# Modulated multi-head attention followed by a top-two mixture of experts

A Trainium2 kernel in raw Bass, and a series of changes to it. Each change is traced through the code, then its result is given.

`over_stages` runs 18 stages. In stage b the scores of batch b are formed while the front of batch b + 1, the second half of the attention of batch b - 1 and the tail of batch b - 2 are interleaved over 16 steps `r`. The tensor engine forms each score block twice: `pass_a` feeds `maxima` on the vector engine, and `pass_b` feeds `exps` on the scalar engine, whose result `values` multiplies with `Vt`. The GPSIMD engine splits `q`, `k` and the maxima into three bfloat16 parts, and the sync engine moves data through DRAM in one fixed order of calls. The shared `misc` buffer is handed round in the order of `misc_table`, with `s_misc_full` and `s_misc_read` counting fills and reads. Every engine runs its own list in order, so a kernel is free of deadlock only when those lists and all the semaphore counts agree.

## The inputs

The reference program's inputs, by name, type and shape:

~~~text
L0_attn_x: float32 [16, 512, 128]
L0_attn_Wq: float32 [128, 128]
L0_attn_Wk: float32 [128, 128]
L0_attn_Wv: float32 [128, 128]
L0_ffn_w1: float32 [8, 128, 256]
L0_ffn_b1: float32 [8, 256]
L0_ffn_w2: float32 [8, 128, 256]
L0_ffn_b2: float32 [8, 256]
L0_ffn_w3: float32 [8, 256, 128]
L0_ffn_b3: float32 [8, 128]
L0_ffn_gate_w: float32 [128, 8]
L0_c: float32 [16, 128]
L0_wmod: float32 [128, 768]
~~~

## The kernel

This version passes the check below. Parts that the changes do not touch are left out, as marked.

~~~python
from contextlib import ExitStack
import numpy as np
import concourse.bass as bass
from concourse import mybir
F32 = mybir.dt.float32
BF16 = mybir.dt.bfloat16
U32 = mybir.dt.uint32
I32 = mybir.dt.int32
ALU = mybir.AluOpType
ACT = mybir.ActivationFunctionType
AX_X = mybir.AxisListType.X
P = 128
NB, S, D = 16, 512, 128
HEADS, DK = 16, 8
G = D // DK
TOK = S // HEADS
PARTS = 3
ROWS = PARTS * PARTS * DK
MROW = 96
QUADS = 16
STEPS = 4 * QUADS
LAG = 9
TT = S // P
E, HID = 8, 256
HC = HID // P
EPS = 1e-5
DMA = 16
def misc_uses(b):
    uses = [
        (1, "max_rows", b - 1, 3), (2, "x_turn", b + 1, 0), (3, "q", b + 1, 0), (4, "mean", b - 2, 0),
        (5, "max_rows", b, 0), (6, "k", b + 1, 0), (7, "v", b + 1, 0), (8, "var", b - 2, 0),
        (9, "max_rows", b, 1), (11, "z_turn", b - 2, 0), (13, "max_rows", b, 2),
    ]
    return [u for u in uses if 0 <= u[2] < NB]
def misc_table():
    order = [("x_turn", 0, 0), ("q", 0, 0), ("k", 0, 0), ("v", 0, 0)]
    for b in range(NB + 2):
        order += [u[1:] for u in misc_uses(b)]
    return {u: n for n, u in enumerate(order)}
MISC = misc_table()
MISC_PER_STAGE = len(misc_uses(5))
def misc_index(what, b, g=0):
    if isinstance(b, int):
        return MISC[(what, b, g)]
    return (b - 5) * MISC_PER_STAGE + MISC[(what, 5, g)]
def build(nc, x, wqT, wkT, wvT, w1, b1T, w2, b2T, w3, b3, gate_w, cT, wmod, out):
    ctx = ExitStack()
    with ctx:
        def sb(name, shape, dt=F32):
            return ctx.enter_context(nc.sbuf_tensor(name, shape, dt))
        def sem(name):
            return ctx.enter_context(nc.semaphore(name))
        def dram(name, shape, dt=F32):
            return nc.dram_tensor(name, shape, dt, kind="Internal").ap()
        q_dram = dram("q_dram", [PARTS, DK, G, S], BF16)
        k_dram = dram("k_dram", [PARTS, DK, G, S], BF16)
        v_dram = dram("v_dram", [S, D])
        h_dram = dram("h_dram", [NB, D, S])
        o_dram = dram("o_dram", [2, 2 * DK, G, S])
        x2_dram = dram("x2_dram", [NB, S, D])
        gb_dram = dram("gb_dram", [NB, D])
        ident = sb("ident", [P, P])
        ident_bf = sb("ident_bf", [P, P], BF16)
        mean_mat = sb("mean_mat", [P, P])
        neg_half = sb("neg_half", [P, TT])
        iota8 = sb("iota8", [P, E])
        wq_sb = sb("wq_sb", [P, D])
        wk_sb = sb("wk_sb", [P, D])
        wv_sb = sb("wv_sb", [P, D])
        w1_sb = sb("w1_sb", [P, E, HID])
        w2_sb = sb("w2_sb", [P, E, HID])
# ... lines 72 to 86 left out
        k_land = sb("k_land", [P, G, S], BF16)
        v_land = sb("v_land", [P, HEADS * 4, DK])
        Vt = sb("Vt", [P, 2, HEADS * 4, 2 * DK])
        probs = sb("probs", [P, 8, S])
        x_in = sb("x_in", [P, TT, D])
# ... lines 92 to 98 left out
        q_f = sb("q_f", [P, S])
        k_f = sb("k_f", [P, S])
        v_f = sb("v_f", [P, TT, D])
        q_rest = sb("q_rest", [P, S])
        k_rest = sb("k_rest", [P, S])
        q_parts = sb("q_parts", [P, PARTS, S], BF16)
        k_parts = sb("k_parts", [P, PARTS, S], BF16)
        neg_max = sb("neg_max", [P, 2, 16])
        max_rest = sb("max_rest", [P, 16])
        max_parts = sb("max_parts", [P, PARTS, 16], BF16)
        max_rows = sb("max_rows", [PARTS * 16, P], BF16)
        o_sb = sb("o_sb", [P, 2, S])
        num_den = sb("num_den", [P, 2, S])
        h_back = sb("h_back", [P, S])
        x_back = sb("x_back", [P, TT, D])
        den_inv = sb("den_inv", [P, S])
        attn = sb("attn", [P, S])
        y = sb("y", [P, S])
        y_stats = sb("y_stats", [P, 6])
        y_mv = sb("y_mv", [P, 2])
        y_mean = sb("y_mean", [P, 1])
        y_dev = sb("y_dev", [P, 1])
        y_dev2 = sb("y_dev2", [P, 1])
        y_sq = sb("y_sq", [P, 1])
        y_ve = sb("y_ve", [P, 1])
# ... lines 124 to 153 left out
        bank = [ctx.enter_context(nc.psum_tensor(f"bank{i}", [P, S], F32)) for i in range(8)]
# ... lines 155 to 192 left out
        s_v_loaded = sem("s_v_loaded")
        s_a = sem("s_a")
        s_max = sem("s_max")
        s_split_max = [sem(f"s_split_max{i}") for i in range(4)]
        s_max_moved = sem("s_max_moved")
        s_b = sem("s_b")
        s_exp = sem("s_exp")
        s_pv = sem("s_pv")
        s_o = sem("s_o")
        s_o_stored = [sem(f"s_o_stored{i}") for i in range(2)]
        s_back = sem("s_back")
        s_x_back = sem("s_x_back")
        s_den_inv = sem("s_den_inv")
        s_attn = sem("s_attn")
        s_y = sem("s_y")
        s_y_stats = sem("s_y_stats")
        s_y_mv = sem("s_y_mv")
        s_y_dev = sem("s_y_dev")
        s_y_dev2 = sem("s_y_dev2")
        s_y_sq = sem("s_y_sq")
        s_y_rstd = sem("s_y_rstd")
        s_y_scale = sem("s_y_scale")
        s_y_shift = sem("s_y_shift")
        s_z = sem("s_z")
        s_x2_stored = sem("s_x2_stored")
# ... lines 218 to 242 left out
        def over_stages(eng, stage):
            stage(0, 0)
            stage(1, 1)
            with eng.Fori(1, NB // 2 - 1, 1) as i:
                stage(2 * i, 0)
                stage(2 * i + 1, 1)
            for b in range(NB - 2, NB + 2):
                stage(b, b % 2)
        def has(b, first, last):
            return not isinstance(b, int) or first <= b <= last
        def later(b, n=1):
            return not isinstance(b, int) or b >= n
        N_CONST = 11
        def wait_apart(eng, semaphore, value):
            if isinstance(value, bass.RuntimeValue):
                value = eng.to_reg(value)
            eng.wait_ge(s_const, N_CONST)
            eng.wait_ge(semaphore, value)
        @block.sync
        def _(sp):
# ... lines 263 to 267 left out
            def x_load(b):
                if later(b):
                    wait_apart(sp, s_x_norm, b)
                sp.dma_start(x_in[:], x[b].rearrange("(t p) c -> p t c", p=P)).then_inc(s_x_in, DMA)
# ... lines 272 to 286 left out
            def q_load(b):
                if later(b):
                    wait_apart(sp, s_q_relaid, 8 * b)
                sp.wait_ge(s_q_stored, (b + 1) * PARTS * DMA)
                for i in range(PARTS):
                    row = i * PARTS * DK
                    sp.dma_start(q_land[row:row + PARTS * DK],
                                 q_dram[i:i + 1].rearrange("i d g s -> i d (g s)").broadcast_to([PARTS, DK, G * S]))\
                        .then_inc(s_q_landed, DMA)
            def k_load(b):
                if later(b):
                    wait_apart(sp, s_k_relaid, 4 * b)
                sp.wait_ge(s_k_stored, (b + 1) * PARTS * DMA)
                for i in range(PARTS):
                    row = i * PARTS * DK
                    sp.dma_start(k_land[row:row + PARTS * DK], k_dram.rearrange("j d g s -> (j d) g s"))\
                        .then_inc(s_k_landed, DMA)
            def v_load(b):
                if later(b):
                    wait_apart(sp, s_v_relaid, b)
                sp.wait_ge(s_v_stored, (b + 1) * DMA)
                for g in range(4):
                    sp.dma_start(
                        v_land[32 * g:32 * g + TOK].rearrange("p (n i) d -> p n (i d)", n=HEADS),
                        v_dram.rearrange("(n p) (g w) -> g p n w", p=TOK, g=4)[g]).then_inc(s_v_loaded, DMA)
            def max_move(b, par, g):
                sp.wait_ge(s_misc_read, misc_index("max_rows", b, g) + 1)
                for i in range(PARTS):
                    sp.dma_start(Qt[par][MROW + i:MROW + i + 1, 4 * g:4 * g + 4]
                                 .rearrange("o h (c p) -> o (h c) p", p=P), max_rows[16 * i:16 * i + 16])\
                        .then_inc(s_max_moved, DMA)
            def o_store(b, par, g):
                sp.wait_ge(s_o, 4 * b + g + 1)
                for h in range(4):
                    sp.dma_start(
                        o_dram[par, :, :, P * g + TOK * h:P * g + TOK * h + TOK],
                        o_sb[32 * h:32 * h + 2 * DK, g % 2, :].rearrange("d (g s) -> d g s", s=TOK))\
                        .then_inc(s_o_stored[g % 2], DMA)
            def back_load(b, par):
                for i in range(2):
                    sp.wait_ge(s_o_stored[i], (b + 1) * 8 * DMA)
                if later(b):
                    sp.wait_ge(s_y, b)
                for w in range(2):
                    sp.dma_start(num_den[:, w], o_dram[par, w * DK:w * DK + DK].rearrange("d g s -> g d s"))\
                        .then_inc(s_back, DMA)
                wait_apart(sp, s_h_stored, (b + 1) * DMA)
                sp.dma_start(h_back[:], h_dram[b]).then_inc(s_back, DMA)
            def x_back_load(b):
                if later(b):
                    wait_apart(sp, s_misc_read, misc_index("z_turn", b - 1) + 1)
                sp.dma_start(x_back[:], x[b].rearrange("(t p) c -> p t c", p=P)).then_inc(s_x_back, DMA)
            def x2_store(b):
                wait_apart(sp, s_misc_read, misc_index("z_turn", b) + 1)
                sp.dma_start(x2_dram[b].rearrange("(t p) c -> p t c", p=P), x2_out[:]).then_inc(s_x2_stored, DMA)
            def stage(b, par):
                if has(b, 1, NB):
                    max_move(b - 1, 1 - par, 3)
                    o_store(b - 1, 1 - par, 1)
                if has(b, 0, NB - 2):
                    front_store(b + 1, "x_turn")
                if has(b, 0, NB - 3):
                    x_load(b + 2)
                if has(b, 0, NB - 1):
                    max_move(b, par, 0)
                if has(b, 2, NB + 1):
                    x_back_load(b - 2)
                if has(b, 1, NB):
                    o_store(b - 1, 1 - par, 2)
                if has(b, 0, NB - 2):
                    front_store(b + 1, "q")
                    q_load(b + 1)
                    front_store(b + 1, "v")
                    front_store(b + 1, "k")
                if has(b, 0, NB - 1):
                    max_move(b, par, 1)
                if has(b, 0, NB - 2):
                    k_load(b + 1)
                if has(b, 1, NB):
                    o_store(b - 1, 1 - par, 3)
                if has(b, 0, NB - 2):
                    v_load(b + 1)
                if has(b, 1, NB):
                    back_load(b - 1, 1 - par)
                if has(b, 2, NB + 1):
                    x2_store(b - 2)
                if has(b, 0, NB - 1):
                    max_move(b, par, 2)
                    o_store(b, par, 0)
            x_load(0)
            for dst, src in (
                (w1_sb[:], w1.rearrange("e i h -> i e h")), (w2_sb[:], w2.rearrange("e i h -> i e h")),
                (b1_sb[:], b1T.rearrange("(c p) e -> p c e", p=P)),
                (b2_sb[:], b2T.rearrange("(c p) e -> p c e", p=P)),
            ):
                sp.dma_start(dst, src).then_inc(s_expert_w, DMA)
            for c in range(HC):
                sp.dma_start(w3_sb[:, :, c], w3[:, c * P:(c + 1) * P].rearrange("e p d -> p e d")).then_inc(s_expert_w, DMA)
            sp.wait_ge(s_const, N_CONST)
            for t in range(TT):
                sp.dma_start(b3_sb[32 * t:32 * t + E, t], b3).then_inc(s_expert_w, DMA)
            front_store(0, "x_turn")
# ... lines 389 to 397 left out
            def f_load(b, par):
                if later(b, 2):
                    wait_apart(sp, s_fin, b - 1)
                sp.dma_start(x2[:, par], x2_dram[b].rearrange("(t p) c -> p t c", p=P)).then_inc(s_x2[par], DMA)
                sp.dma_start(gb_all[:, par], gb_dram[bass.ds(b, 1)].broadcast_to([P, D])).then_inc(s_x2[par], DMA)
            def f_store(b, par):
                wait_apart(sp, s_fin, b + 1)
                sp.dma_start(out[b].rearrange("(t p) c -> p t c", p=P), y_out[:, par]).then_inc(s_out[par], DMA)
# ... lines 406 to 420 left out
        def _(pool):
# ... lines 422 to 435 left out
            def split(src, rest, parts, done, k):
                pool.tensor_copy(parts[:, 0], src).then_inc(done[0], 1)
                pool.wait_ge(done[0], k + 1)
                pool.tensor_tensor(rest, src, parts[:, 0], ALU.subtract).then_inc(done[1], 1)
                wait_apart(pool, done[1], k + 1)
                pool.tensor_copy(parts[:, 1], rest).then_inc(done[2], 1)
                pool.wait_ge(done[2], k + 1)
                pool.tensor_tensor(parts[:, 2], rest, parts[:, 1], ALU.subtract).then_inc(done[3], 1)
            def split_q(b):
                wait_apart(pool, s_misc_read, misc_index("q", b) + 1)
                if later(b):
                    wait_apart(pool, s_q_stored, b * PARTS * DMA)
                split(q_f[:], q_rest[:], q_parts, s_split_q, b)
            def split_k(b):
                wait_apart(pool, s_misc_read, misc_index("k", b) + 1)
                if later(b):
                    wait_apart(pool, s_k_stored, b * PARTS * DMA)
                split(k_f[:], k_rest[:], k_parts, s_split_k, b)
            def split_max(b, g):
                gg = 4 * b + g
                pool.wait_ge(s_max, (gg + 1) * 16)
                if g or later(b):
                    pb, pg = (b, g - 1) if g else (b - 1, 3)
                    wait_apart(pool, s_misc_full, misc_index("max_rows", pb, pg) + 1)
                split(neg_max[:, g % 2], max_rest[:], max_parts, s_split_max, gg)
            def relay_k(b, par, g):
                wait_apart(pool, s_k_landed, (b + 1) * PARTS * DMA)
                if g == 0 and later(b, 2):
                    wait_apart(pool, s_b, (b - 1) * STEPS)
                pool.tensor_copy(
# ... lines 466 to 469 left out
            def relay_v(b, par):
                wait_apart(pool, s_v_loaded, (b + 1) * 4 * DMA)
                if later(b, 2):
                    wait_apart(pool, s_pv, (b - 1) * QUADS)
                pool.tensor_copy(Vt[:, par, :, 0:DK], v_land[:]).then_inc(s_v_relaid, 1)
            def x_power(b):
                pool.wait_ge(s_x_ve, b + 1)
                pool.tensor_tensor(x_rstd[:], x_ve[:], neg_half[:], ALU.pow).then_inc(s_x_rstd, 1)
            def y_power(b):
                pool.wait_ge(s_misc_read, misc_index("var", b) + 1)
                pool.tensor_tensor(y_rstd[:], y_ve[:], neg_half[:, 0:1], ALU.pow).then_inc(s_y_rstd, 1)
            def add_h(b):
                pool.wait_ge(s_den_inv, b + 1)
                pool.tensor_tensor(attn[:], num_den[:, 0], den_inv[:], ALU.mult).then_inc(s_attn, 1)
                pool.wait_ge(s_attn, b + 1)
                if later(b):
                    pool.wait_ge(s_z, b)
                pool.tensor_tensor(y[:], attn[:], h_back[:], ALU.add).then_inc(s_y, 1)
            def stage(b, par):
                if has(b, 1, NB):
                    split_max(b - 1, 3)
                if has(b, 0, NB - 2):
                    x_power(b + 1)
                if has(b, 2, NB + 1):
                    add_h(b - 2)
                if has(b, 0, NB - 1):
                    relay_k(b, par, 2)
                    relay_k(b, par, 3)
                    split_max(b, 0)
                if has(b, 0, NB - 2):
                    split_q(b + 1)
                if has(b, 0, NB - 1):
                    relay_v(b, par)
                if has(b, 0, NB - 2):
                    split_k(b + 1)
                if has(b, 0, NB - 1):
                    split_max(b, 1)
                if has(b, 2, NB + 1):
                    y_power(b - 2)
                if has(b, 0, NB - 2):
                    relay_k(b + 1, 1 - par, 0)
                if has(b, 0, NB - 1):
                    split_max(b, 2)
                if has(b, 0, NB - 2):
                    relay_k(b + 1, 1 - par, 1)
            x_power(0)
            split_q(0)
            split_k(0)
            relay_k(0, 0, 0)
# ... lines 519 to 524 left out
        def _(dve):
# ... lines 526 to 531 left out
            def link(ins):
                link_count[0] += 1
                ins.then_inc(s_mod_chain, 1)
                dve.wait_ge(s_mod_chain, link_count[0])
# ... lines 536 to 539 left out
            link(dve.tensor_scalar(scales, scales, 1.0, None, ALU.add))
            link(dve.tensor_scalar(mod_sign[:], gates, 0.0, 2.0, ALU.is_ge, ALU.mult))
            link(dve.tensor_scalar(mod_sign[:], mod_sign[:], 1.0, None, ALU.subtract))
            link(dve.tensor_tensor(mod_abs[:], mod_sign[:], gates, ALU.mult))
            link(dve.tensor_scalar(mod_abs[:], mod_abs[:], 0.25, None, ALU.max))
            dve.tensor_tensor(gates, mod_sign[:], mod_abs[:], ALU.mult).then_inc(s_mod, 1)
            dve.wait_ge(s_gb_mm, 1)
            dve.tensor_copy(gb_rows[:], misc[0:NB, 0:D]).then_inc(s_gb, 1)
            def stats(src, st, mv, ve, k, s_st, s_mv, s_ve):
                for t in range(TT):
                    dve.bn_stats(st[:, t], src[:, t]).then_inc(s_st, 1)
                wait_apart(dve, s_st, TT * (k + 1))
                for t in range(TT):
                    dve.bn_aggr(mv[:, t], st[:, t]).then_inc(s_mv, 1)
                dve.wait_ge(s_mv, TT * (k + 1))
                dve.tensor_scalar(ve[:], mv[:, :, 1], EPS, None, ALU.add).then_inc(s_ve, 1)
            def normalise(src, dst, mv, rs, shift, k, s_shift, done):
                dve.scalar_tensor_tensor(shift[:], mv[:, :, 0], -1.0, rs[:], ALU.mult, ALU.mult)\
                    .then_inc(s_shift, 1)
                dve.wait_ge(s_shift, k + 1)
                for t in range(TT):
                    ins = dve.tensor_scalar(dst[:, t], src[:, t], rs[:, t:t + 1], shift[:, t:t + 1],
                                            ALU.mult, ALU.add)
                ins.then_inc(done, 1)
            def front_stats(b):
                dve.wait_ge(s_x_in, (b + 1) * DMA)
                stats(x_in, x_stats, x_mv, x_ve, b, s_x_stats, s_x_mv, s_x_ve)
            def front_norm(b):
                dve.wait_ge(s_x_rstd, b + 1)
                if later(b):
                    dve.wait_ge(s_misc_full, misc_index("x_turn", b - 1) + 1)
                normalise(x_in, x_norm, x_mv, x_rstd, x_shift, b, s_x_shift, s_x_norm)
            def maxima(b, r):
                g, c = r // 4, r % 4
                if c == 0 and (g >= 2 or later(b)):
                    dve.wait_ge(s_split_max[3], 4 * b + g - 1)
                for h in range(4):
                    dve.wait_ge(s_a, b * STEPS + 4 * r + h + 1)
                    dve.tensor_reduce(neg_max[:, g % 2, 4 * h + c:4 * h + c + 1], score_a[(4 * r + h) % 3][:],
                                      AX_X, ALU.max, negate=True).then_inc(s_max, 1)
            def end_inv(b):
                dve.wait_ge(s_back, (b + 1) * 3 * DMA)
                dve.reciprocal(den_inv[:], num_den[:, 1]).then_inc(s_den_inv, 1)
            def end_stats(b):
                dve.wait_ge(s_y, b + 1)
                dve.bn_stats(y_stats[:], y[:]).then_inc(s_y_stats, 1)
                wait_apart(dve, s_y_stats, b + 1)
                dve.bn_aggr(y_mv[:], y_stats[:]).then_inc(s_y_mv, 1)
            def end_dev(b):
                dve.wait_ge(s_misc_full, misc_index("mean", b) + 1)
                dve.tensor_copy(y_mean[:], misc[:, 0:1]).then_inc(s_misc_read, 1)
                dve.wait_ge(s_misc_read, misc_index("mean", b) + 1)
                dve.tensor_tensor(y_dev[:], y_mv[:, 0:1], y_mean[:], ALU.subtract).then_inc(s_y_dev, 1)
                dve.wait_ge(s_y_dev, b + 1)
                dve.tensor_tensor(y_dev2[:], y_dev[:], y_dev[:], ALU.mult).then_inc(s_y_dev2, 1)
                dve.wait_ge(s_y_dev2, b + 1)
                dve.tensor_tensor(y_sq[:], y_dev2[:], y_mv[:, 1:2], ALU.add).then_inc(s_y_sq, 1)
            def end_var(b):
                dve.wait_ge(s_misc_full, misc_index("var", b) + 1)
                dve.tensor_scalar(y_ve[:], misc[:, 0:1], EPS, None, ALU.add).then_inc(s_misc_read, 1)
            def end_z(b):
                dve.wait_ge(s_y_rstd, b + 1)
                dve.tensor_tensor(y_scale[:], mod[:, 2, bass.ds(b, 1)], y_rstd[:], ALU.mult).then_inc(s_y_scale, 1)
                dve.wait_ge(s_y_scale, b + 1)
                dve.scalar_tensor_tensor(y_shift[:], y_mean[:], -1.0, y_scale[:], ALU.mult, ALU.mult)\
                    .then_inc(s_y_shift, 1)
                dve.wait_ge(s_y_shift, b + 1)
                if later(b):
                    dve.wait_ge(s_misc_full, misc_index("z_turn", b - 1) + 1)
                dve.tensor_scalar(z[:], y[:], y_scale[:], y_shift[:], ALU.mult, ALU.add).then_inc(s_z, 1)
            def end_x2(b):
                dve.wait_ge(s_misc_full, misc_index("z_turn", b) + 1)
                if later(b):
                    dve.wait_ge(s_x2_stored, b * DMA)
                dve.wait_ge(s_x_back, (b + 1) * DMA)
                dve.tensor_tensor(x2_out[:].rearrange("p t c -> p (t c)"), misc[:],
                                  x_back[:].rearrange("p t c -> p (t c)"), ALU.add).then_inc(s_misc_read, 1)
            def stage(b, par):
                for r in range(QUADS):
                    if has(b, 0, NB - 2):
                        if r == 0:
                            front_stats(b + 1)
                        if r == 1:
                            front_norm(b + 1)
                    if has(b, 2, NB + 1):
                        if r == 3:
                            end_stats(b - 2)
                        if r == 5:
                            end_dev(b - 2)
                        if r == 9:
                            end_var(b - 2)
                        if r == 11:
                            end_z(b - 2)
                        if r == 12:
                            end_x2(b - 2)
                    if has(b, 0, NB - 1):
                        maxima(b, r)
                    if r == 15 and has(b, 1, NB):
                        end_inv(b - 1)
            front_stats(0)
            front_norm(0)
            over_stages(dve, stage)
            def f_piece(b, par, e):
                if e == 0:
                    dve.wait_ge(s_x2[par], (b - par + 2) * DMA)
                    stats(x2[:, par], f_stats, f_mv, f_ve, b, s_f_stats, s_f_mv, s_f_ve)
                if e == 1:
                    dve.wait_ge(s_f_rstd, b + 1)
                    if later(b):
                        dve.wait_ge(s_f_full, 4 * b - 3)
                    normalise(x2[:, par], f_norm, f_mv, f_rstd, f_shift, b, s_f_shift, s_f_norm)
                if e == 3:
                    dve.wait_ge(s_f_full, 4 * b + 2)
                    dve.tensor_copy(logits[:].rearrange("p t e -> p (t e)"), misc[:, 0:TT * E])\
                        .then_inc(s_f_read, 1)
                    wait_apart(dve, s_f_read, 4 * b + 2)
                    for t in range(TT):
                        dve.max(top[:, t], logits[:, t]).then_inc(s_top, 1)
                    dve.wait_ge(s_top, TT * (b + 1))
                    if later(b):
                        dve.wait_ge(s_tanh, b)
                    dve.tensor_tensor(top_gap[:], top[:, :, 0], top[:, :, 1], ALU.subtract).then_inc(s_gap, 1)
                    for t in range(TT):
                        dve.max_index(top_at[:, t], top[:, t], logits[:, t]).then_inc(s_top_at, 1)
                if e == 4:
                    dve.wait_ge(s_top_at, (TT + 1) * b + TT)
                    dve.tensor_copy(top_at_f[:], top_at[:, :, 0:2]).then_inc(s_top_at, 1)
                    dve.wait_ge(s_tanh, b + 1)
                    for k in range(2):
                        dve.tensor_scalar(score[:, k], top_tanh[:], 0.5 - k, 0.5, ALU.mult, ALU.add)\
                            .then_inc(s_score, 1)
                    dve.wait_ge(s_top_at, (TT + 1) * (b + 1))
                    dve.wait_ge(s_score, 2 * (b + 1))
                    for k in range(2):
                        for t in range(TT):
                            dve.tensor_scalar(pick[:, k, t], iota8[:], top_at_f[:, t, k:k + 1],
                                              score[:, k, t:t + 1], ALU.is_equal, ALU.mult).then_inc(s_pick, 1)
                    dve.wait_ge(s_pick, 2 * TT * (b + 1))
                    dve.tensor_tensor(w_dense[par][:, :, 0:E], pick[:, 0], pick[:, 1], ALU.add).then_inc(s_wd, 1)
                if e == 6:
                    dve.wait_ge(s_f_full, 4 * b + 4)
                    dve.tensor_copy(acc[:, par].rearrange("p t c -> p (t c)"), misc[:]).then_inc(s_f_read, 1)
            def expert(b, par, e):
                for c in range(HC):
# ... lines 684 to 688 left out
                    dve.scalar_tensor_tensor(hidden[slot], up_bank[2 * c + 1][:], b2_sb[:, c, e:e + 1],
                                             gate_act[:, c], ALU.add, ALU.mult).then_inc(s_hid, 1)
            def add_expert(b, par, e):
                w = b * E + e
# ... lines 693 to 697 left out
                for t in range(TT):
                    ins = dve.scalar_tensor_tensor(acc[:, par, t], down_bank[e % 2][:, P * t:P * t + P],
                                                   w_dense[par][:, t, e:e + 1], acc[:, par, t],
                                                   ALU.mult, ALU.add)
                ins.then_inc(s_acc, 1)
            def finish(b, par):
# ... lines 704 to 730 left out
        def _(act):
# ... lines 732 to 734 left out
            def evacuate(what, b, g=0):
                act.wait_ge(s_misc_full, misc_index(what, b, g) + 1)
                if what == "x_turn":
                    if later(b):
                        act.wait_ge(s_h_stored, b * DMA)
                    ins = act.activation(hT[:], misc[:], ACT.Identity, bias=mod[:, 0, bass.ds(b, 1)],
                                         scale=mod[:, 1, bass.ds(b, 1)])
                if what == "q":
                    if later(b):
                        act.wait_ge(s_split_q[1], b)
                    ins = act.activation(q_f[:], misc[:], ACT.Copy)
                if what == "k":
                    if later(b):
                        act.wait_ge(s_split_k[1], b)
                    ins = act.activation(k_f[:], misc[:], ACT.Copy)
                if what == "v":
                    if later(b):
                        act.wait_ge(s_v_stored, b * DMA)
                    ins = act.activation(v_f[:].rearrange("p t c -> p (t c)"), misc[:], ACT.Copy)
                if what == "max_rows":
                    if g or later(b):
                        act.wait_ge(s_max_moved, (4 * b + g) * PARTS * DMA)
                    ins = act.activation(max_rows[:], misc_bf[0:PARTS * 16, 0:P], ACT.Copy)
                ins.then_inc(s_misc_read, 1)
            def exps(b, j):
                if j >= 2 or later(b):
                    act.wait_ge(s_pv, b * QUADS + j - 1)
                for h in range(4):
                    n = b * STEPS + 4 * j + h
                    act.wait_ge(s_b, n + 1)
                    act.activation(probs[:, 4 * (j % 2) + h], score_b[(4 * j + h) % 3][:], ACT.Exp).then_inc(s_exp, 1)
            def relay_q(b, par, k):
                act.wait_ge(s_q_landed, (b + 1) * PARTS * DMA)
                if k == 0 and later(b, 2):
                    act.wait_ge(s_b, (b - 1) * STEPS)
                act.activation(Qt[par][:, 2 * k:2 * k + 2].rearrange("p n (g s) -> p n g s", g=G),
                               q_land[:].rearrange("p g (n s) -> p n g s", n=HEADS)[:, 2 * k:2 * k + 2],
                               ACT.Copy).then_inc(s_q_relaid, 1)
            def copy_o(b, g):
                act.wait_ge(s_pv, b * QUADS + 4 * g + 4)
                if g >= 2 or later(b):
                    act.wait_ge(s_o_stored[g % 2], (2 * b + g // 2) * 4 * DMA)
                act.activation(o_sb[:, g % 2], pv_bank[:], ACT.Copy).then_inc(s_o, 1)
            def stage(b, par):
                for r in range(QUADS):
                    if r < LAG and has(b, 1, NB):
                        exps(b - 1, r + QUADS - LAG)
                    if r >= LAG and has(b, 0, NB - 1):
                        exps(b, r - LAG)
                    if r <= LAG and (r + QUADS - LAG) % 4 == 0 and has(b, 1, NB):
                        copy_o(b - 1, (r + QUADS - LAG) // 4 - 1)
                    if r == LAG + 4 and has(b, 0, NB - 1):
                        copy_o(b, 0)
                    for q, what, db, g in misc_uses(5):
                        if q == r and what in ("x_turn", "q", "k", "v", "max_rows"):
                            if has(b, max(0, 5 - db), NB - 1 + 5 - db):
                                evacuate(what, b + (db - 5), g)
                    if LAG <= r and has(b, 0, NB - 2):
                        relay_q(b + 1, 1 - par, r - LAG)
                    if r == 0 and has(b, 0, NB - 1):
                        relay_q(b, par, QUADS - LAG)
            for what in ("x_turn", "q", "k", "v"):
                evacuate(what, 0)
            for k in range(QUADS - LAG):
                relay_q(0, 0, k)
            over_stages(act, stage)
            def f_piece(b, par, e):
                if e == 2:
                    act.wait_ge(s_f_full, 4 * b + 1)
                    act.activation(h2T[par], misc[:], ACT.Identity, bias=mod[:, 3, bass.ds(b, 1)],
                                   scale=mod[:, 4, bass.ds(b, 1)]).then_inc(s_f_read, 1)
                if e == 4:
                    act.wait_ge(s_gap, b + 1)
                    if later(b):
                        act.wait_ge(s_score, 2 * b)
                    act.activation(top_tanh[:], top_gap[:], ACT.Tanh, scale=0.5).then_inc(s_tanh, 1)
                if e == 5:
                    act.wait_ge(s_f_full, 4 * b + 3)
                    act.activation(w_rows[par][:], misc[:, 0:P], ACT.Copy).then_inc(s_f_read, 1)
            def expert(b, par, e):
                for c in range(HC):
                    u = (b * E + e) * HC + c
                    act.wait_ge(s_up, u + 1)
                    if e or later(b):
                        act.wait_ge(s_hid, u - 1)
                    act.activation(gate_act[:, c], up_bank[2 * c][:], ACT.Silu, bias=b1_sb[:, c, e:e + 1])\
                        .then_inc(s_act, 1)
            def f_batch(b, par, ahead):
                for e in range(E):
                    expert(b, par, e)
                    if ahead:
                        f_piece(b + 1, 1 - par, e)
# ... lines 827 to 836 left out
        def _(pe):
            pe.wait_ge(s_w, 6 * DMA)
            pe.wait_ge(s_const, N_CONST)
            pe.wait_ge(s_c_silu, 1)
            for j in range(6):
                ins = pe.matmul(misc[:, j * NB:(j + 1) * NB], wmod_sb[:, j], c_silu[:], start=True, stop=True)
            ins.then_inc(s_mod_mm, 1)
            pe.wait_ge(s_mod, 1)
            pe.transpose(misc[0:NB, 0:D], mod[:, 5], ident[:]).then_inc(s_gb_mm, 1)
            pe.wait_ge(s_gb, 1)
            def fill(what, b, g=0):
                n = misc_index(what, b, g)
                if what != "x_turn" or later(b):
                    n = n if isinstance(n, int) else pe.to_reg(n)
                    parts_ready = 4 * b + g + 1
                    if what == "max_rows" and not isinstance(b, int):
                        parts_ready = pe.to_reg(parts_ready)
                    wait_apart(pe, s_misc_read, n)
                if what == "x_turn":
                    pe.wait_ge(s_x_norm, b + 1)
                    for t in range(TT):
                        ins = pe.transpose(misc[:, P * t:P * t + P], x_norm[:, t], ident[:])
                if what in ("q", "k"):
                    w = wq_sb if what == "q" else wk_sb
                    ins = pe.matmul(misc[:], w[:], hT[:], start=True, stop=True)
                if what == "v":
                    for t in range(TT):
                        ins = pe.matmul(misc[:, P * t:P * t + P], hT[:, P * t:P * t + P], wv_sb[:],
                                        start=True, stop=True)
                if what == "max_rows":
                    pe.wait_ge(s_split_max[3], parts_ready)
                    ins = pe.transpose(misc_bf[0:PARTS * 16, 0:P], max_parts[:].rearrange("p i n -> p (i n)"),
                                       ident_bf[:])
                if what == "mean":
                    pe.wait_ge(s_y_mv, b + 1)
                    ins = pe.matmul(misc[:, 0:1], mean_mat[:], y_mv[:, 0:1], start=True, stop=True)
                if what == "var":
                    pe.wait_ge(s_y_sq, b + 1)
                    ins = pe.matmul(misc[:, 0:1], mean_mat[:], y_sq[:], start=True, stop=True)
                if what == "z_turn":
                    pe.wait_ge(s_z, b + 1)
                    for t in range(TT):
                        ins = pe.transpose(misc[:, P * t:P * t + P], z[:, P * t:P * t + P], ident[:])
                ins.then_inc(s_misc_full, 1)
            def pass_a(b, par, r, h):
                n, c = 4 * (r // 4) + h, r % 4
                m = b * STEPS + 4 * r + h
                if r % 4 == 0 and h == 0:
                    pe.wait_ge(s_q_relaid, 8 * b + r // 2 + 2)
                    pe.wait_ge(s_k_relaid, 4 * b + r // 4 + 1)
                s = 4 * r + h
                if s >= 3:
                    pe.wait_ge(s_max, m - 2)
                elif s == 0 and later(b):
                    pe.wait_ge(s_max, m)
                pe.matmul(score_a[s % 3][:], Qt[par][:, n, P * c:P * c + P], Kt[par][:, n],
                          start=True, stop=True).then_inc(s_a, 1)
            def pass_b(b, par, j, h):
                n, c = 4 * (j // 4) + h, j % 4
                m = b * STEPS + 4 * j + h
                if c == 0 and h == 0:
                    pe.wait_ge(s_max_moved, (4 * b + j // 4 + 1) * PARTS * DMA)
                s = 4 * j + h
                if s >= 3:
                    pe.wait_ge(s_exp, m - 2)
                elif s == 0 and later(b):
                    pe.wait_ge(s_exp, m)
                pe.matmul(score_b[s % 3][:], Kt[par][:, n, P * c:P * c + P], Qt[par][:, n],
                          start=True, stop=True).then_inc(s_b, 1)
            def values(b, par, j):
                g, c = j // 4, j % 4
                pe.wait_ge(s_exp, b * STEPS + 4 * j + 4)
                if j == 0:
                    pe.wait_ge(s_v_relaid, b + 1)
                if c == 0 and (g or later(b)):
                    pe.wait_ge(s_o, 4 * b + g)
                for h in range(4):
                    ins = pe.matmul(pv_bank[32 * h:32 * h + 2 * DK, :], Vt[:, par, 4 * (4 * g + h) + c], probs[:, 4 * (j % 2) + h],
                                    start=(c == 0), stop=(c == 3), tile_position=(0, 32 * h))
                ins.then_inc(s_pv, 1)
            def stage(b, par):
                for r in range(QUADS):
                    for h in range(4):
                        if has(b, 0, NB - 1):
                            pass_a(b, par, r, h)
                        if r < LAG and has(b, 1, NB):
                            pass_b(b - 1, 1 - par, r + QUADS - LAG, h)
                        if r >= LAG and has(b, 0, NB - 1):
                            pass_b(b, par, r - LAG, h)
                    if r <= LAG and has(b, 1, NB):
                        values(b - 1, 1 - par, r + QUADS - LAG - 1)
                    if r > LAG and has(b, 0, NB - 1):
                        values(b, par, r - LAG - 1)
                    for q, what, db, g in misc_uses(5):
                        if q == r and has(b, max(0, 5 - db), NB - 1 + 5 - db):
                            fill(what, b + (db - 5), g)
# ... lines 933 to 935 left out
            def f_piece(b, par, e):
                if e == 2:
                    if later(b):
                        pe.wait_ge(s_f_read, 4 * b)
                    pe.wait_ge(s_f_norm, b + 1)
                    for t in range(TT):
                        ins = pe.transpose(misc[:, P * t:P * t + P], f_norm[:, t], ident[:])
                    ins.then_inc(s_f_full, 1)
                if e == 3:
                    pe.wait_ge(s_f_read, 4 * b + 1)
                    for t in range(TT):
                        ins = pe.matmul(misc[:, E * t:E * t + E], h2T[par][:, P * t:P * t + P], gw_sb[:],
                                        start=True, stop=True)
                    ins.then_inc(s_f_full, 1)
                if e == 5:
                    pe.wait_ge(s_f_read, 4 * b + 2)
                    pe.wait_ge(s_wd, b + 1)
                    pe.transpose(misc[:, 0:P], w_dense[par][:].rearrange("p t e -> p (t e)"), ident[:])\
                        .then_inc(s_f_full, 1)
                if e == 6:
                    pe.wait_ge(s_f_read, 4 * b + 3)
                    for t in range(TT):
                        ins = pe.matmul(misc[:, P * t:P * t + P], w_rows[par][:], b3_sb[:, t],
                                        start=True, stop=True)
                    ins.then_inc(s_f_full, 1)
# ... lines 961 to 1000 left out
def kernel(**inputs):
# ... lines 1002 to 1013 left out
    args = {n[3:]: nc.dram_tensor(n, v.shape, F32, kind="ExternalInput").ap() for n, v in laid.items()}
    args["out"] = nc.dram_tensor("out", (NB, S, D), F32, kind="ExternalOutput").ap()
# ... lines 1016 to 1018 left out
~~~

## The check

Each version is built for the chip and then run in the instruction-level simulator with its race detector on. The run must end, and the outputs must be finite and agree with the reference within bounds. A version can fail by a data race (a PSUM bank conflict among them), a semaphore race, a deadlock, NaN or inf, wrong values, a read of memory that it has not written, or a refusal by the build. The simulator fills memory that was never written with NaN and refuses most reads of bytes that still belong to an earlier tile.

## Change 1, to the kernel above

~~~diff
--- before.py
+++ after.py
@@ -778,25 +778,23 @@
             def stage(b, par):
                 for r in range(QUADS):
                     if r < LAG and has(b, 1, NB):
-                        exps(b - 1, r + QUADS - LAG)
+                        exps(b - 1, r + LAG)
                     if r >= LAG and has(b, 0, NB - 1):
                         exps(b, r - LAG)
-                    if r <= LAG and (r + QUADS - LAG) % 4 == 0 and has(b, 1, NB):
-                        copy_o(b - 1, (r + QUADS - LAG) // 4 - 1)
-                    if r == LAG + 4 and has(b, 0, NB - 1):
+                    if r in (0, 4, 8) and has(b, 1, NB):
+                        copy_o(b - 1, 1 + r // 4)
+                    if r == 12 and has(b, 0, NB - 1):
                         copy_o(b, 0)
                     for q, what, db, g in misc_uses(5):
                         if q == r and what in ("x_turn", "q", "k", "v", "max_rows"):
                             if has(b, max(0, 5 - db), NB - 1 + 5 - db):
                                 evacuate(what, b + (db - 5), g)
-                    if LAG <= r and has(b, 0, NB - 2):
-                        relay_q(b + 1, 1 - par, r - LAG)
-                    if r == 0 and has(b, 0, NB - 1):
-                        relay_q(b, par, QUADS - LAG)
+                    if 10 <= r < 14 and has(b, 0, NB - 2):
+                        relay_q(b + 1, 1 - par, r - 10)
             for what in ("x_turn", "q", "k", "v"):
                 evacuate(what, 0)
-            for k in range(QUADS - LAG):
-                relay_q(0, 0, k)
+            for g in range(4):
+                relay_q(0, 0, g)
             over_stages(act, stage)
             def f_piece(b, par, e):
                 if e == 2:
@@ -847,10 +845,6 @@
             def fill(what, b, g=0):
                 n = misc_index(what, b, g)
                 if what != "x_turn" or later(b):
-                    n = n if isinstance(n, int) else pe.to_reg(n)
-                    parts_ready = 4 * b + g + 1
-                    if what == "max_rows" and not isinstance(b, int):
-                        parts_ready = pe.to_reg(parts_ready)
                     wait_apart(pe, s_misc_read, n)
                 if what == "x_turn":
                     pe.wait_ge(s_x_norm, b + 1)
@@ -864,7 +858,7 @@
                         ins = pe.matmul(misc[:, P * t:P * t + P], hT[:, P * t:P * t + P], wv_sb[:],
                                         start=True, stop=True)
                 if what == "max_rows":
-                    pe.wait_ge(s_split_max[3], parts_ready)
+                    pe.wait_ge(s_split_max[3], 4 * b + g + 1)
                     ins = pe.transpose(misc_bf[0:PARTS * 16, 0:P], max_parts[:].rearrange("p i n -> p (i n)"),
                                        ident_bf[:])
                 if what == "mean":
~~~

The change re-indexes the scalar engine's `exps`, `copy_o` and `relay_q` calls within a stage, with four `relay_q` calls per batch, and drops explicit register conversions in `fill`. Two things are to be checked: whether `relay_q` fills every head of `Qt` and raises `s_q_relaid` to the counts `pass_a` and `q_load` await, and whether `exps` takes each `score_b` block once, in `pass_b`'s order.

`relay_q` still copies `Qt[par][:, 2 * k:2 * k + 2]` and adds 1 to `s_q_relaid`. The prologue now calls it with 0 to 3, so batch 0 gets heads 0 to 7 and a count of 4. `pass_a` waits for `8 * b + r // 2 + 2`, which is 2 at r = 0, 4 at r = 4 and 6 at r = 8. `q_load(1)` waits for 8.

In `stage(0, 0)` the tensor engine stops at r = 8 with 4 against 6. The next `relay_q` calls start at r = 10 on the scalar engine, behind `exps(0, 0)` at r = 9. That call waits on `s_b` for 1, which `pass_b(0, 0, 0, 0)` gives at r = 9 of the stopped tensor engine. The circle is closed. `relay_q(1, 1, 0)` would also need `q_load(1)`, held at 4 against 8.

The `exps` order is a second fault. `r - LAG` ends at 6 and `r + LAG` starts at 9, so blocks 7 and 8 are missed and 16 and 17 are named. It lies in `stage(1, 1)`, after the stop.

Verdict: it deadlocks.

Result: the version deadlocked.

~~~text
DeadlockException: Deadlock detected!
simulate(): machine quiescent with 22 timeline(s) still parked — deadlock:
  core 0 I-116: parked on SemWait { wait: SyncWait { sync_type: semaphore, id: 134, ant_name: Some("s_q_relaid"), wait_mode: sem_ge_imm, wait_value: Some(8), wait_reg: None }, receive_overhead_ns: 0 }
  core 0 I-1639: parked on SemWait { wait: SyncWait { sync_type: semaphore, id: 138, ant_name: Some("s_a"), wait_mode: sem_ge_imm, wait_value: Some(33), wait_reg: None }, receive_overhead_ns: 7 }
  core 0 I-1641: parked on DeviceAcquire { device: Engine { engine: DVE, component: WAIT_STAGE }, role: OTHER, parts: DeviceParts { mask: 65535, mode: 0 } }
  core 0 I-1643: parked on DeviceAcquire { device: Engine { engine: DVE, component: WAIT_STAGE }, role: OTHER, parts: DeviceParts { mask: 65535, mode: 0 } }
[cut]
~~~

## Change 2, to the kernel above

This one passes the check and is taken as given; a later change starts from it.

~~~diff
--- before.py
+++ after.py
@@ -56,7 +56,8 @@
         k_dram = dram("k_dram", [PARTS, DK, G, S], BF16)
         v_dram = dram("v_dram", [S, D])
         h_dram = dram("h_dram", [NB, D, S])
-        o_dram = dram("o_dram", [2, 2 * DK, G, S])
+        o_dram = dram("o_dram", [2, DK + 1, G, S])
+        inv_dram = dram("inv_dram", [2, G, S])
         x2_dram = dram("x2_dram", [NB, S, D])
         gb_dram = dram("gb_dram", [NB, D])
         ident = sb("ident", [P, P])
@@ -108,7 +109,9 @@
         max_parts = sb("max_parts", [P, PARTS, 16], BF16)
         max_rows = sb("max_rows", [PARTS * 16, P], BF16)
         o_sb = sb("o_sb", [P, 2, S])
-        num_den = sb("num_den", [P, 2, S])
+        num = sb("num", [P, S])
+        den = sb("den", [P, G * S // P])
+        inv = sb("inv", [P, G * S // P])
         h_back = sb("h_back", [P, S])
         x_back = sb("x_back", [P, TT, D])
         den_inv = sb("den_inv", [P, S])
@@ -202,7 +205,9 @@
         s_o_stored = [sem(f"s_o_stored{i}") for i in range(2)]
         s_back = sem("s_back")
         s_x_back = sem("s_x_back")
-        s_den_inv = sem("s_den_inv")
+        s_den = sem("s_den")
+        s_inv = sem("s_inv")
+        s_inv_stored = sem("s_inv_stored")
         s_attn = sem("s_attn")
         s_y = sem("s_y")
         s_y_stats = sem("s_y_stats")
@@ -320,18 +325,26 @@
                 for h in range(4):
                     sp.dma_start(
                         o_dram[par, :, :, P * g + TOK * h:P * g + TOK * h + TOK],
-                        o_sb[32 * h:32 * h + 2 * DK, g % 2, :].rearrange("d (g s) -> d g s", s=TOK))\
+                        o_sb[32 * h:32 * h + DK + 1, g % 2, :].rearrange("d (g s) -> d g s", s=TOK))\
                         .then_inc(s_o_stored[g % 2], DMA)
             def back_load(b, par):
                 for i in range(2):
                     sp.wait_ge(s_o_stored[i], (b + 1) * 8 * DMA)
                 if later(b):
                     sp.wait_ge(s_y, b)
-                for w in range(2):
-                    sp.dma_start(num_den[:, w], o_dram[par, w * DK:w * DK + DK].rearrange("d g s -> g d s"))\
-                        .then_inc(s_back, DMA)
+                sp.dma_start(den[:], o_dram[par, DK].rearrange("g s -> (g s)").rearrange("(p i) -> p i", p=P))\
+                    .then_inc(s_den, DMA)
+                sp.dma_start(num[:], o_dram[par, 0:DK].rearrange("d g s -> g d s")).then_inc(s_back, DMA)
                 wait_apart(sp, s_h_stored, (b + 1) * DMA)
                 sp.dma_start(h_back[:], h_dram[b]).then_inc(s_back, DMA)
+            def inv_store(b, par):
+                sp.wait_ge(s_inv, b + 1)
+                sp.dma_start(inv_dram[par].rearrange("g s -> (g s)").rearrange("(p i) -> p i", p=P), inv[:])\
+                    .then_inc(s_inv_stored, DMA)
+            def inv_load(b, par):
+                sp.wait_ge(s_inv_stored, (b + 1) * DMA)
+                sp.dma_start(den_inv[:], inv_dram[par].rearrange("(g o) s -> g o s", o=1).broadcast_to([G, DK, S]))\
+                    .then_inc(s_back, DMA)
             def x_back_load(b):
                 if later(b):
                     wait_apart(sp, s_misc_read, misc_index("z_turn", b - 1) + 1)
@@ -370,9 +383,13 @@
                     back_load(b - 1, 1 - par)
                 if has(b, 2, NB + 1):
                     x2_store(b - 2)
+                if has(b, 1, NB):
+                    inv_store(b - 1, 1 - par)
                 if has(b, 0, NB - 1):
                     max_move(b, par, 2)
                     o_store(b, par, 0)
+                if has(b, 1, NB):
+                    inv_load(b - 1, 1 - par)
             x_load(0)
             for dst, src in (
                 (w1_sb[:], w1.rearrange("e i h -> i e h")), (w2_sb[:], w2.rearrange("e i h -> i e h")),
@@ -479,8 +496,8 @@
                 pool.wait_ge(s_misc_read, misc_index("var", b) + 1)
                 pool.tensor_tensor(y_rstd[:], y_ve[:], neg_half[:, 0:1], ALU.pow).then_inc(s_y_rstd, 1)
             def add_h(b):
-                pool.wait_ge(s_den_inv, b + 1)
-                pool.tensor_tensor(attn[:], num_den[:, 0], den_inv[:], ALU.mult).then_inc(s_attn, 1)
+                pool.wait_ge(s_back, (b + 1) * 3 * DMA)
+                pool.tensor_tensor(attn[:], num[:], den_inv[:], ALU.mult).then_inc(s_attn, 1)
                 pool.wait_ge(s_attn, b + 1)
                 if later(b):
                     pool.wait_ge(s_z, b)
@@ -500,10 +517,9 @@
                     split_q(b + 1)
                 if has(b, 0, NB - 1):
                     relay_v(b, par)
+                    split_max(b, 1)
                 if has(b, 0, NB - 2):
                     split_k(b + 1)
-                if has(b, 0, NB - 1):
-                    split_max(b, 1)
                 if has(b, 2, NB + 1):
                     y_power(b - 2)
                 if has(b, 0, NB - 2):
@@ -578,8 +594,10 @@
                     dve.tensor_reduce(neg_max[:, g % 2, 4 * h + c:4 * h + c + 1], score_a[(4 * r + h) % 3][:],
                                       AX_X, ALU.max, negate=True).then_inc(s_max, 1)
             def end_inv(b):
-                dve.wait_ge(s_back, (b + 1) * 3 * DMA)
-                dve.reciprocal(den_inv[:], num_den[:, 1]).then_inc(s_den_inv, 1)
+                dve.wait_ge(s_den, (b + 1) * DMA)
+                if later(b):
+                    dve.wait_ge(s_inv_stored, b * DMA)
+                dve.reciprocal(inv[:], den[:]).then_inc(s_inv, 1)
             def end_stats(b):
                 dve.wait_ge(s_y, b + 1)
                 dve.bn_stats(y_stats[:], y[:]).then_inc(s_y_stats, 1)
@@ -634,7 +652,7 @@
                             end_x2(b - 2)
                     if has(b, 0, NB - 1):
                         maxima(b, r)
-                    if r == 15 and has(b, 1, NB):
+                    if r == 11 and has(b, 1, NB):
                         end_inv(b - 1)
             front_stats(0)
             front_norm(0)
~~~

## Change 3, to the kernel above

~~~diff
--- before.py
+++ after.py
@@ -500,10 +500,9 @@
                     split_q(b + 1)
                 if has(b, 0, NB - 1):
                     relay_v(b, par)
+                    split_max(b, 1)
                 if has(b, 0, NB - 2):
                     split_k(b + 1)
-                if has(b, 0, NB - 1):
-                    split_max(b, 1)
                 if has(b, 2, NB + 1):
                     y_power(b - 2)
                 if has(b, 0, NB - 2):
~~~

The change moves `split_max(b, 1)` ahead of `split_k(b + 1)` in the GPSIMD engine's `stage`. Two things are to be checked: whether the waits of `split_max(b, 1)` on `s_max` and `s_misc_full` can be met without `split_k(b + 1)` having run, and whether `front_store(b + 1, "k")`, which precedes `max_move(b, 1)` on the sync queue, still gets its data without a cycle of waits.

For g = 1 the wait `pool.wait_ge(s_max, (gg + 1) * 16)` asks for 64b + 32, the `maxima` of r = 0 to 7. Those wait on `s_split_max[3]` for 4b - 1 at r = 0 and 4b at r = 4, counts that end with `split_max(b - 1, 3)`. The `s_misc_full` wait names `max_rows` of group 0, filled at r = 5 after `split_max(b, 0)`, an earlier call. `evacuate("k", b + 1)` at r = 6 waits on `s_split_k[1]` for b + 1, given by the splits up to batch b. None of this needs `split_k(b + 1)`.

`split_k(b + 1)` waits for that evacuation and for `s_k_stored` at (b + 1) * 48, the stores of batches 0 to b. The call now ahead of it relies on `max_move(b - 1, 3)`, through `s_max_moved` at 4b * 48, which heads the sync stage. So `split_k` feeds `front_store(b + 1, "k")`, and `split_max(b, 1)` feeds `max_move(b, 1)`; both edges run from GPSIMD to sync, and neither split waits on `front_store(b + 1, "k")` or on a sync call after it in that stage. The two calls use separate buffers, `max_parts` and `k_parts` among them.

Verdict: it passes the check.

Result: the version passed the check.

## Change 4, on top of change 2

~~~diff
--- before.py
+++ after.py
@@ -517,9 +517,10 @@
                     split_q(b + 1)
                 if has(b, 0, NB - 1):
                     relay_v(b, par)
-                    split_max(b, 1)
                 if has(b, 0, NB - 2):
                     split_k(b + 1)
+                if has(b, 0, NB - 1):
+                    split_max(b, 1)
                 if has(b, 2, NB + 1):
                     y_power(b - 2)
                 if has(b, 0, NB - 2):
~~~

The change moves `split_max(b, 1)` back behind `split_k(b + 1)` in the GPSIMD engine's `stage`, keeping the compact reciprocal. Two things are to be checked: whether `split_k(b + 1)` can finish without any wait that depends on `split_max(b, 1)`, and whether `back_load`, queued behind `max_move(b, 1)`, can raise `s_den` while the vector engine waits in `end_inv` at `r == 11`.

`split_k(b + 1)` waits on `s_misc_read` for the evacuation of `k` at r = 6 and on `s_k_stored` for (b + 1) * 48, the stores of batches 0 to b. `max_rows` of group 1 is filled at r = 9, later in `misc_table` than `k`. `maxima` needs `split_max(b, 1)` first at r = 12, through `s_split_max[3]` at 4b + 2. So the chain to r = 6 and `split_k` itself finish without it.

When the vector engine stands in `end_inv(b - 1)` at r = 11, `maxima` has brought `s_max` to 64b + 48, above the 64b + 32 that `split_max(b, 1)` asks. `end_var(b - 2)` at r = 9 has freed `misc`, so the tensor engine fills `max_rows` at r = 9 and `max_move(b, 1)` proceeds. `k_load(b + 1)` then has the parts of `split_k(b + 1)`, and `o_store(b - 1, 1 - par, 3)` has `copy_o(b - 1, 3)`, also at r = 9. `back_load(b - 1)` waits on `s_y` for b - 1, already seen by `end_stats(b - 2)` at r = 3. Its `den` DMA precedes `x2_store(b - 2)`, so `s_den` rises and `end_inv` continues.

Verdict: it passes the check.

Result: the version passed the check.
